# A change to a kernel

A Trainium2 kernel in raw Bass. Each change is traced through the code before it is run; then its result is given, and at the end why.

## The inputs

The reference program's inputs, by name, type and shape:

~~~text
x: float32 [4, 512, 256]
ctx_1024: float32 [4, 512, 256]
L0_xattn_Wq: float32 [256, 256]
L0_xattn_bq: float32 [256]
L0_xattn_Wk: float32 [256, 256]
L0_xattn_bk: float32 [256]
L0_xattn_Wv: float32 [256, 256]
L0_xattn_bv: float32 [256]
L0_xattn_Wo: float32 [256, 256]
L0_xattn_bo: float32 [256]
L0_ffn_gate_w: float32 [8, 256]
L0_ffn_gate_b: float32 [8]
L0_ffn_w0: float32 [8, 512, 256]
L0_ffn_b0: float32 [8, 512]
L0_ffn_w1: float32 [8, 512, 256]
L0_ffn_b1: float32 [8, 512]
L0_ffn_w2: float32 [8, 256, 512]
L0_ffn_b2: float32 [8, 256]
~~~

## The kernel

This version passes the check below. Parts that the changes do not touch are left out, as marked.

~~~python
from contextlib import ExitStack
import concourse.bass as bass
from concourse import mybir
P = 128
ALU = mybir.AluOpType
ACT = mybir.ActivationFunctionType
F32 = mybir.dt.float32
F32R = mybir.dt.float32r
BF16 = mybir.dt.bfloat16
I32 = mybir.dt.int32
U32 = mybir.dt.uint32
AX_X = mybir.AxisListType.X
B, L, D = 4, 512, 256
H, HD = 16, 16
E, FH = 8, 512
TOPK = 3
HALF = L // 2
DT = D // P
TILES = B * L // P
TPB = L // P
NPAIR = B * H
EPS = 1e-5
KINDS = 4
BLOCKS = (2 * B * L + E * (P - 1)) // P
RING = 3
BLOCKS_PAD = BLOCKS + 2
W01 = 2 * DT * FH
W2 = (FH // P) * D
BCOLS = 2 * FH + D
FAR = 4096.0
HOTS = 3
PAD = -3.0e38
C_FWD = 0
C_INV = C_FWD + 4 * 256
C_TABS = C_INV + KINDS * 256
C_ID = 0
C_IND = C_ID + P
C_TRI = C_IND + 16
C_ONE = C_TRI + P
C_IOTA = C_ONE + P
C_PART = C_IOTA + P
C_THR = C_PART + 1
C_TILE = C_THR + TILES
C_ROW = C_TILE + TILES
C_END = C_ROW + 1
def build(nc, x, ctx_in, wqkvo, bqk, bvo, gate_w, gate_b, w_01, w_2, b_ffn, tabs, const, out):
    with ExitStack() as ctx:
        def sem(name):
            return ctx.enter_context(nc.semaphore(name))
        KB16 = TILES * D * 4
        AT_WH, AT_WL, AT_W2 = 0, E * W01 * 4, 2 * E * W01 * 4
        AT_C, AT_F = AT_WH + E * W01 * 2, AT_WH + E * W01 * 2 + KB16
        AT_D, AT_E = AT_WL + E * W01 * 2, AT_WL + E * W01 * 2 + KB16
        AT_XS, AT_G = AT_W2, AT_W2 + KB16
        AT_B = AT_W2 + E * W2 * 4
        AT_TABS = AT_B + TILES * D * 4
        AT_WATT = AT_TABS + C_TABS * 4
        AT_RT = AT_WATT + 4 * DT * D * 4
        AT_BHOT = AT_RT + 12 * TILES * E * 4
        AT_CST = AT_BHOT + RING * P * 4
        AT_SMALL = (AT_CST + C_END * 4 + 31) // 32 * 32
        base = (nc.sbuf_base + 31) // 32 * 32
        def at(name, offset, shape, dt=F32):
            return nc.alloc_sbuf_tensor_at(name, shape, dt, offset=base + offset)
        small_at = [AT_SMALL]
        def small(name, shape, dt=F32):
            t = at(name, small_at[0], shape, dt)
            n = 4
            for m in shape[1:]:
                n *= m
            small_at[0] += (n + 31) // 32 * 32
            return t
# ... lines 73 to 81 left out
        before = cst[:, C_TRI:C_ONE]
        ones = cst[:, C_ONE:C_IOTA]
        iota = cst[:, C_IOTA:C_PART]
# ... lines 85 to 87 left out
        bias_row = cst[:, C_ROW:C_END]
# ... lines 89 to 93 left out
        v_bias = at("v_bias", AT_RT, [1, D])
# ... lines 95 to 107 left out
        HALF_E = DT * FH
        EARLY = 4
        EXPERTS = [*range(EARLY), 5, 4, 6, 7]
        HALVES = [2 * e + m for e in EXPERTS for m in range(2)]
        N_EARLY, N_MID = 2 * EARLY, 2 * EARLY + 2
        xn = buf_b[:, 0:TILES * D].rearrange("p (t d) -> p t d", d=D)
        v_spec = buf_b[:, 0:B * KINDS * D].rearrange("p (b k j) -> p b k j", b=B, k=KINDS)
# ... lines 115 to 129 left out
        W_ = L + 8
# ... lines 131 to 149 left out
        lg, lg2, m1, m2, cum_a, cum_b, tot, rank, rtmp, cand = (rt[:, n] for n in range(10))
# ... lines 151 to 160 left out
        NS = 2 * TILES
# ... lines 162 to 164 left out
        eb_t = at("eb_t", AT_WATT + 4096, [P, BLOCKS_PAD * E])[:, :]
        eb = small("eb", [P, BLOCKS_PAD])
        eb_i = small("eb_i", [P, BLOCKS_PAD], I32)
        e_hot = small("e_hot", [P, BLOCKS_PAD])
        idx_f = small("idx_f", [P, 3, BLOCKS])
        slot_gate = small("slot_gate", [P, BLOCKS_PAD])
        idx = small("idx", [P, 2, BLOCKS_PAD], I32)
        gate_t = at("gate_t", AT_WATT, [P, 1024])[:, :].rearrange("p (n c t) -> p n c t", n=2, c=DT * 2)
        bias_raw = buf_g[0:64, 1024:1024 + BCOLS]
        bias_hi = at("bias_hi", AT_G + 4 * (1024 + BCOLS), [64, BCOLS], F32R)
        gate_w_of = [small(f"gate_w_of{n}", [P, 1]) for n in range(RING)]
        sil = [at(f"sil{n}", o, [P, FH])[:, :]
               for n, o in enumerate((AT_RT + W2 * 4, AT_WATT + 2 * RING * D * 4, AT_B))]
        act_hi = at("act_hi", AT_B + RING * FH * 4, [P, FH // P, P], F32R)
# ... lines 179 to 187 left out
        xn2_dram = nc.dram_tensor("xn2_dram", [B * L, D], F32).ap()
        out_rows = out.rearrange("b l d -> (b l) d")
        ps = [ctx.enter_context(nc.psum_tensor(f"ps{n}", [P, 512], F32)) for n in range(8)]
        s_fwd, s_inv, s_zeros = sem("s_fwd"), sem("s_inv"), sem("s_zeros")
        s_cst, s_watt, s_small, s_fb = sem("s_cst"), sem("s_watt"), sem("s_small"), sem("s_fb")
        s_x = [sem(f"s_xin{b}") for b in range(B)]
        s_c = [sem(f"s_cin{b}") for b in range(B)]
# ... lines 195 to 197 left out
        s_fill, s_evac = sem("s_fill"), sem("s_evac")
# ... lines 199 to 203 left out
        s_yre, s_yim, s_vb = sem("s_yre"), sem("s_yim"), sem("s_vb")
        s_z, s_zc, s_zt, s_o, s_x1 = sem("s_z"), sem("s_zc"), sem("s_zt"), sem("s_o"), sem("s_x1")
        s_xn2, s_gt, s_gtc, s_lg = sem("s_xn2"), sem("s_gt"), sem("s_gtc"), sem("s_lg")
        s_m12, s_rexp, s_hot, s_rank = sem("s_m12"), sem("s_rexp"), sem("s_hot"), sem("s_rank")
        s_rowd, s_outd = sem("s_rowd"), sem("s_outd")
        s_slot, s_idxp, s_idx = sem("s_slot"), sem("s_idxp"), sem("s_idx")
        s_fbias, s_blkhot, s_tilehot = sem("s_fbias"), sem("s_blkhot"), sem("s_tilehot")
        s_gparts, s_gp, s_gs = sem("s_gparts"), sem("s_gp"), sem("s_gs")
        v_step, p_step = sem("v_step"), sem("p_step")
        s_raw = [sem(f"s_raw{e}") for e in range(E)]
        s_hi, s_lo, s_w2, s_xth = sem("s_hi"), sem("s_lo"), sem("s_w2"), sem("s_xth")
# ... lines 215 to 222 left out
        def chain(eng, step):
            n = [0]
            def link(ins):
                n[0] += 1
                ins.then_inc(step, 1)
                eng.wait_ge(step, n[0])
            return link
        N_C, N_X, N_QK = DT * B, 2 * DT * B, 4 * DT * B
        V_AHEAD = 2
        FILL_BANKS = [ps[n] for n in (0, 1, 2, 3, 6, 7)]
        NB = len(FILL_BANKS)
        FILLS = N_QK + 2 * B
        @block.sync
        def _(sp):
# ... lines 237 to 247 left out
            def raw_in(e):
                sp.dma_start(raw_w[:, e * W01:(e + 1) * W01], w_01[e]).then_inc(s_raw[e], 16)
# ... lines 250 to 263 left out
            for b in range(B + 1):
                if b < B:
                    sp.wait_ge(s_x1, 2 * (b + 1))
                    sp.dma_start(ov[b], xs[:, b * TPB:(b + 1) * TPB, :]).then_inc(s_outd, 16)
                if b:
# ... lines 269 to 277 left out
        def _(pool):
            link = chain(pool, p_step)
            def split_lo(k):
                pool.wait_ge(s_hi, k + 1)
                c = slice(HALVES[k] * HALF_E, (HALVES[k] + 1) * HALF_E)
                nc.gpsimd.tensor_tensor(wl[:, c], raw_w[:, c], wh[:, c].bitcast(F32), ALU.subtract).then_inc(s_lo, 1)
            for b in range(1, B):
                pool.wait_ge(s_c[b], 16)
                lo, hi = cs[:, b * TPB:b * TPB + 2, :], cs[:, b * TPB + 2:b * TPB + 4, :]
                nc.gpsimd.tensor_tensor(uv_c[:, b, 0], lo, hi, ALU.add).then_inc(s_uvc, 1)
                nc.gpsimd.tensor_tensor(uv_c[:, b, 1], lo, hi, ALU.subtract).then_inc(s_uvc, 1)
            pool.wait_ge(s_small, 16 * 5)
            nc.gpsimd.tensor_scalar(qk_bias[:, :, :], qk_bias[:, :, :], float(L), None, ALU.mult).then_inc(s_bias, 1)
            nc.gpsimd.tensor_scalar(v_bias[:, :], v_bias[:, :], float(L), None, ALU.mult).then_inc(s_bias, 1)
            for k in range(N_EARLY):
                split_lo(k)
            pool.wait_ge(s_xn, B)
            for t in range(TILES):
                nc.gpsimd.tensor_tensor(xs[:, t, :], xs[:, t, :], o_bias[:, :], ALU.add).then_inc(s_xbo, 1)
            def y_im(b):
                v = v_spec[:, b].rearrange("p (o r) (h e) -> p o r h e", o=2, e=HD)
                w = w_spec[:, :, b * H:(b + 1) * H].rearrange("p (o r) h -> p o r h", o=2)
                wim = w[:, :, 1, :].unsqueeze(3).broadcast_to([P, 2, H, HD])
                wre2 = w_re2[:, :, b * H:(b + 1) * H].unsqueeze(3).broadcast_to([P, 2, H, HD])
                t3 = y_tmp[2].rearrange("p (o h e) -> p o h e", o=2, e=HD)
                t4 = y_tmp[3].rearrange("p (o h e) -> p o h e", o=2, e=HD)
                yim = y_spec[b % 2].rearrange("p (o r) (h e) -> p o r h e", o=2, e=HD)[:, :, 1]
                for o in range(2):
                    nc.gpsimd.tensor_tensor(t3[:, o], v[:, o, 0], wim[:, o], ALU.mult)
                    ins = nc.gpsimd.tensor_tensor(t4[:, o], v[:, o, 1], wre2[:, o], ALU.mult)
                link(ins)
                if b >= 2:
                    pool.wait_ge(s_z, DT * (b - 1))
                for o in range(2):
                    ins = nc.gpsimd.tensor_tensor(yim[:, o], t3[:, o], t4[:, o], ALU.add)
                ins.then_inc(s_yim, 1)
                pool.wait_ge(s_yim, b + 1)
            def z_second(b):
                for jt in range(DT):
                    n = b * DT + jt
                    pool.wait_ge(s_zc, n + 1)
                    z = z_tmp[n % 4]
                    nc.gpsimd.tensor_tensor(zt[:, jt, b, HALF:L], z[:, 0:HALF], z[:, HALF:L],
                                            ALU.subtract).then_inc(s_zt2, 1)
            for k in range(N_EARLY, N_MID):
                split_lo(k)
            pool.wait_ge(s_wtab, 1)
            pool.wait_ge(s_vb, 1)
            y_im(0)
            for b in range(B):
                if b + 1 < B:
                    y_im(b + 1)
                z_second(b)
            for k in range(N_MID, 2 * E):
                split_lo(k)
            pool.wait_ge(s_blkhot, 1)
            for k in range(2):
                sl = slice(k * TILES, (k + 1) * TILES)
# ... lines 336 to 338 left out
            def gather(i):
                nc.gpsimd.indirect_dma_start(
                    out=xg[i % RING], out_offset=None, in_=xn2_dram,
                    in_offset=bass.IndirectOffsetOnAxis(idx[:, 0, i:i + 1], axis=0)).then_inc(s_xg[i % RING], 16)
            pool.wait_ge(s_idx, 1)
            pool.wait_ge(s_rowd, 16 * B)
            for i in range(RING):
                gather(i)
            pool.wait_ge(s_xtp, 1)
            gather(RING)
            pool.wait_ge(s_outd, 16 * B)
            pool.wait_ge(s_idx, 2)
            for i in range(BLOCKS):
                if i + RING + 1 < BLOCKS:
                    pool.wait_ge(s_xtp, i + 2)
                    gather(i + RING + 1)
                pool.wait_ge(s_yb, i + 1)
                if i:
                    pool.wait_ge(s_sc, 16 * i)
                nc.gpsimd.indirect_dma_start(
                    out=out_rows, out_offset=bass.IndirectOffsetOnAxis(idx[:, 1, i:i + 1], axis=0),
                    in_=yb[i % RING], in_offset=None, bounds_check=B * L - 1, oob_is_err=False,
                    compute_op=ALU.add).then_inc(s_sc, 16)
            pool.wait_ge(s_sc, 16 * BLOCKS)
        @block.scalar
        def _(act):
            act.dma_start(tab[:, 0:C_INV], tabs[:, 0:C_INV]).then_inc(s_fwd, 16)
            act.dma_start(qk_bias[:, :, :].rearrange("p n c -> p (n c)"), bqk).then_inc(s_small, 16)
            act.dma_start(v_bias[:, :], bvo[0:1, :]).then_inc(s_small, 16)
            act.dma_start(o_bias[:, :], bvo[1:2, :].broadcast_to([P, D])).then_inc(s_small, 16)
            act.dma_start(gw[:, :, :], gate_w.rearrange("(c p) e -> p c e", p=P)).then_inc(s_small, 16)
            act.dma_start(gb[:, :], gate_b.broadcast_to([P, E])).then_inc(s_small, 16)
            def copy(o, i):
                return nc.scalar.activation(o, i, ACT.Copy)
            def split_hi(k):
                act.wait_ge(s_raw[HALVES[k] // 2], 16)
                c = slice(HALVES[k] * HALF_E, (HALVES[k] + 1) * HALF_E)
                copy(wh[:, c], raw_w[:, c]).then_inc(s_hi, 1)
            def root(n):
                act.wait_ge(s_var, n + 1)
                b = n % B
                nc.scalar.activation(sd[:, b * TPB:(b + 1) * TPB], var[:, b * TPB:(b + 1) * TPB],
                                     ACT.Sqrt).then_inc(s_sd, 1)
            def norm(n, src, dst, done):
                b = n % B
                act.wait_ge(s_rstd, n + 1)
                for t in range(b * TPB, (b + 1) * TPB):
                    ins = nc.scalar.activation(dst[:, t, 0:D], src[:, t, :], ACT.Identity,
                                               scale=rstd[:, t:t + 1], bias=nmr[:, t:t + 1])
                ins.then_inc(done, 1)
            def evacuate(n):
                act.wait_ge(s_fill, n + 1)
                bank = FILL_BANKS[n % NB]
                if n < N_C:
                    dst = c_spec[:, n % DT, n // DT, :]
                elif n < N_X:
                    m = n - N_C
                    if m == 0:
                        act.wait_ge(s_uvc0, 2)
                        act.wait_ge(s_uvc, 2 * (B - 1))
                    dst = x_spec[:, m % DT, m // DT, :]
                elif n < N_QK:
                    b, m = divmod(n - N_X, 2 * DT)
                    if b == 0 and m == 0:
                        act.wait_ge(s_uvx, 2 * B)
                    if b >= 2 and m == 0:
                        act.wait_ge(s_used, b - 1)
                    dst = (k_spec, q_spec)[m // DT][b % 2][:, m % DT, :]
                else:
                    m = n - N_QK
                    dst = v_spec[:, m // 2, 2 * (m % 2):2 * (m % 2) + 2, :].rearrange("p k j -> p (k j)")
                copy(dst, bank[:, :]).then_inc(s_evac, 1)
            def warm_up(func, n):
                act.wait_ge(s_warm, n)
                nc.scalar.activation(warm[:, :], warm[:, :], func).then_inc(s_warm, 1)
# ... lines 414 to 429 left out
            act.wait_ge(s_heads, B)
            copy(pt[:, :, :].rearrange("p k n -> p (k n)"), ps[4][:, 0:KINDS * NPAIR]).then_inc(s_pt, 1)
            act.wait_ge(s_corr, 1)
            nc.scalar.activation(c_eo, ps[5][0:NPAIR, :], ACT.Copy, scale=1.0 / HD).then_inc(s_ceo, 1)
# ... lines 434 to 436 left out
            nc.scalar.activation(t_exp[0:NPAIR, 0:TOPK], top8[0:NPAIR, 0:TOPK], ACT.Exp,
                                 bias=t_neg[0:NPAIR, 0:1]).then_inc(s_exp, 1)
            warm_up(ACT.Sqrt, 2)
            for n in range(N_QK + V_AHEAD + 1, FILLS):
                evacuate(n)
                if n == FILLS - 3:
                    split_hi(N_EARLY)
            split_hi(N_EARLY + 1)
            act.wait_ge(s_wtr, 1)
            copy(w_t[:, :, :].rearrange("p c n -> p (c n)"), ps[5][:, 0:4 * NPAIR]).then_inc(s_wt, 1)
            act.wait_ge(s_wsp, 1)
            copy(w_spec[:, :, :].rearrange("p k n -> p (k n)"), ps[4][:, 0:KINDS * NPAIR]).then_inc(s_wse, 1)
            def z_out(b):
                for n in range(b * DT, (b + 1) * DT):
                    act.wait_ge(s_z, n + 1)
                    if n >= 4:
                        act.wait_ge(s_zt, n - 3)
                        act.wait_ge(s_zt2, n - 3)
                    copy(z_tmp[n % 4], ps[n % 4][:, :]).then_inc(s_zc, 1)
            def gate_out(b):
                for n in (2 * b, 2 * b + 1):
                    act.wait_ge(s_gt, n + 1)
                    if n >= 2:
                        act.wait_ge(s_lg, n - 1)
                    copy(gate_t[:, n % 2].rearrange("p c t -> p (c t)"), ps[n % 2][:, :]).then_inc(s_gtc, 1)
            for b in range(3):
                z_out(b)
            root(B)
# ... lines 465 to 488 left out
            def xt_out(i):
                act.wait_ge(s_xtp, i + 1)
                copy(xt_hi[:, :, :].rearrange("p c t -> p (c t)"), ps[4][:, 0:D]).then_inc(s_xth, 1)
            def expert(i):
                return act.value_load(eb_i[0:1, bass.ds(i, 1)], min_val=0, max_val=E - 1)
            def w2_high(i, e):
                if not (isinstance(i, int) and i == 0):
                    act.wait_ge(s_yp, i)
                copy(w2_hi[:, :], w2[:, bass.ds(e * W2, W2)]).then_inc(s_w2h, 1)
            def silu(i, n):
                act.wait_ge(s_h1, i + 1)
                nc.scalar.activation(sil[n], ps[0][:, :], ACT.Silu).then_inc(s_sil, 1)
            def act_high(i):
                act.wait_ge(s_atp, i + 1)
                copy(act_hi[:, :, :].rearrange("p c t -> p (c t)"), ps[5][:, :]).then_inc(s_ath, 1)
            def y_out(i, n):
                act.wait_ge(s_yp, i + 1)
                nc.scalar.activation(yb[n], ps[6][:, 0:D], ACT.Copy,
                                     scale=slot_gate[:, bass.ds(i, 1)]).then_inc(s_yb, 1)
# ... lines 508 to 513 left out
            def step(i, n, ahead=RING, reused=True):
                if ahead > 1:
                    silu(i + 1, (n + 1) % RING)
                act_high(i)
                if ahead > 2:
                    xt_out(i + 2)
                if ahead > 1:
                    w2_high(i + 1, expert(i + 1))
                if reused:
                    act.wait_ge(s_sc, 16 * (i + 1 - RING))
                y_out(i, n)
# ... lines 525 to 532 left out
        def _(dve):
            link = chain(dve, v_step)
            tt, ts = nc.vector.tensor_tensor, nc.vector.tensor_scalar
            def ln_stats(b, src):
                for t in range(b * TPB, (b + 1) * TPB):
                    ins = nc.vector.bn_stats(stats[:, t, :], src[:, t, :])
                link(ins)
                for t in range(b * TPB, (b + 1) * TPB):
                    ins = nc.vector.bn_aggr(moments[:, t, :], stats[:, t, :])
                link(ins)
                c = slice(b * TPB, (b + 1) * TPB)
                ts(var[:, c], moments[:, c, 1], EPS, None, ALU.add).then_inc(s_var, 1)
            def ln_scale(n):
                b = n % B
                c = slice(b * TPB, (b + 1) * TPB)
                dve.wait_ge(s_sd, n + 1)
                link(nc.vector.reciprocal(rstd[:, c], sd[:, c]))
                link(tt(ltmp[:, c], rstd[:, c], rstd[:, c], ALU.mult))
                link(tt(ltmp[:, c], ltmp[:, c], var[:, c], ALU.mult))
                link(ts(ltmp[:, c], ltmp[:, c], -0.5, 1.5, ALU.mult, ALU.add))
                link(tt(rstd[:, c], rstd[:, c], ltmp[:, c], ALU.mult))
                nc.vector.scalar_tensor_tensor(out=nmr[:, c], in0=moments[:, c, 0], scalar=-1.0,
                                               in1=rstd[:, c], op0=ALU.mult, op1=ALU.mult).then_inc(s_rstd, 1)
            def uv(b):
                dve.wait_ge(s_xn, b + 1)
                lo, hi = xn[:, b * TPB:b * TPB + 2, :], xn[:, b * TPB + 2:b * TPB + 4, :]
                tt(uv_x[:, b, 0], lo, hi, ALU.add).then_inc(s_uvx, 1)
                tt(uv_x[:, b, 1], lo, hi, ALU.subtract).then_inc(s_uvx, 1)
# ... lines 561 to 576 left out
            for b in range(B):
                dve.wait_ge(s_evac, N_X + 2 * DT * (b + 1))
                q, k = q_spec[b % 2], k_spec[b % 2]
                tt(q[:, :, 0], q[:, :, 0], qk_bias[:, 0, :], ALU.add)
# ... lines 581 to 607 left out
            link(nc.vector.max(top8[0:NPAIR, :], corr[:, 0:L]))
            ts(t_neg[0:NPAIR, 0:1], top8[0:NPAIR, 0:1], -1.0, None, ALU.mult).then_inc(s_neg, 1)
            link(nc.vector.tensor_copy(top3[0:NPAIR, 0:TOPK], top8[0:NPAIR, 0:TOPK]))
            link(nc.vector.match_replace(rest, top3[0:NPAIR, :], corr, 3.0e38))
# ... lines 612 to 616 left out
                                                op0=ALU.mult, op1=ALU.mult))
            tt(w_uv[:, 0:HALF], c_w[:, 0:HALF], c_w[:, HALF:L], ALU.add).then_inc(s_wuv, 1)
            tt(w_uv[:, HALF:L], c_w[:, 0:HALF], c_w[:, HALF:L], ALU.subtract).then_inc(s_wuv, 1)
            dve.wait_ge(s_evac, FILLS)
            for b in range(B):
                ins = tt(v_spec[0:1, b, 0, :], v_spec[0:1, b, 0, :], v_bias[:, :], ALU.add)
            ins.then_inc(s_vb, 1)
            dve.wait_ge(s_wse, 1)
            link(nc.vector.tensor_copy(w_re2[:, :, :],
                                       w_spec[:, :, :].rearrange("p (o r) n -> p o r n", o=2)[:, :, 0]))
            link(nc.vector.tensor_copy(w_re2[0:1, 0, :], w_spec[0:1, 1, :]))
            nc.vector.memset(w_spec[0:1, 1, :], 0.0).then_inc(s_wtab, 1)
            dve.wait_ge(s_wtab, 1)
            dve.wait_ge(s_vb, 1)
            def y_re(b):
                v = v_spec[:, b].rearrange("p (o r) (h e) -> p o r h e", o=2, e=HD)
                w = w_spec[:, :, b * H:(b + 1) * H].rearrange("p (o r) h -> p o r h", o=2)
                t1 = y_tmp[0].rearrange("p (o h e) -> p o h e", o=2, e=HD)
                t2 = y_tmp[1].rearrange("p (o h e) -> p o h e", o=2, e=HD)
                yre = y_spec[b % 2].rearrange("p (o r) (h e) -> p o r h e", o=2, e=HD)[:, :, 0]
                for o in range(2):
                    wre = w[:, o, 0, :].unsqueeze(2).broadcast_to([P, H, HD])
                    wim = w[:, o, 1, :].unsqueeze(2).broadcast_to([P, H, HD])
                    tt(t1[:, o], v[:, o, 0], wre, ALU.mult)
                    ins = tt(t2[:, o], v[:, o, 1], wim, ALU.mult)
                link(ins)
                if b >= 2:
                    dve.wait_ge(s_z, DT * (b - 1))
                for o in range(2):
                    ins = tt(yre[:, o], t1[:, o], t2[:, o], ALU.subtract)
                ins.then_inc(s_yre, 1)
                dve.wait_ge(s_yre, b + 1)
            def z_first(b):
                for jt in range(DT):
                    n = b * DT + jt
                    dve.wait_ge(s_zc, n + 1)
                    z = z_tmp[n % 4]
                    tt(zt[:, jt, b, 0:HALF], z[:, 0:HALF], z[:, HALF:L], ALU.add).then_inc(s_zt, 1)
            def residual(b):
                for m in range(2):
                    n = 2 * b + m
                    dve.wait_ge(s_o, n + 1)
                    v = xs[:, 2 * n:2 * n + 2, :].rearrange("p t d -> p (t d)")
                    tt(v, v, ps[4 + n % 4][:, :], ALU.add).then_inc(s_x1, 1)
                dve.wait_ge(s_x1, 2 * (b + 1))
                ln_stats(b, xs)
            dve.wait_ge(s_xbo, TILES)
            y_re(0)
            y_re(1)
            z_first(0)
            y_re(2)
            z_first(1)
            residual(0)
# ... lines 670 to 688 left out
            def bias_hot(i, n):
                ts(bhot[n][:, :], ones, e_hot[:, bass.ds(i, 1)], None, ALU.mult).then_inc(s_bh, 1)
            def xt_low(i):
                dve.wait_ge(s_xth, i + 1)
                tt(xt_lo[:, :, :].rearrange("p c t -> p (c t)"), ps[4][:, 0:D],
                   xt_hi[:, :, :].rearrange("p c t -> p (c t)").bitcast(F32), ALU.subtract).then_inc(s_xtc, 1)
            def gate(i, n):
                dve.wait_ge(s_sil, i + 1)
                dve.wait_ge(s_h0, i + 1)
                tt(sil[n], sil[n], ps[2][:, :], ALU.mult).then_inc(s_act, 1)
            def w2_low(i):
                e = dve.value_load(eb_i[0:1, bass.ds(i, 1)], min_val=0, max_val=E - 1)
                dve.wait_ge(s_w2h, i + 1)
                tt(w2_lo[:, :], w2[:, bass.ds(e * W2, W2)], w2_hi[:, :].bitcast(F32), ALU.subtract).then_inc(s_w2l, 1)
            def act_low(i):
                dve.wait_ge(s_ath, i + 1)
                tt(act_lo[:, :, :].rearrange("p c t -> p (c t)"), ps[5][:, :],
                   act_hi[:, :, :].rearrange("p c t -> p (c t)").bitcast(F32), ALU.subtract).then_inc(s_atl, 1)
            nc.vector.tensor_copy(iota_b[:, :], iota)
            nc.vector.tensor_copy(tile_b[:, :], tile_no)
            def te(a):
                return a.rearrange("p (t e) -> p t e", e=E)
            def over_e(a):
                return a.unsqueeze(2).broadcast_to([P, TILES, E])
            def over_t(a):
                return a.unsqueeze(1).broadcast_to([P, TILES, E])
            dve.wait_ge(s_lg, TILES // 2)
            link(tt(te(lg), te(ps[2][:, 0:TILES * E]), over_t(gb[:, :]), ALU.add))
            for src, mask, k in ((lg, m1, 0), (lg2, m2, 1)):
# ... lines 718 to 731 left out
            link(nc.vector.reciprocal(r16[:, 5, :], r16[:, 4, :]))
            link(tt(r16[:, 6, :], r16[:, 3, :], r16[:, 5, :], ALU.mult))
            dve.wait_ge(s_rank, 1)
            nc.vector.tensor_copy(rank, ps[3][:, 0:P])
            nc.vector.tensor_copy(tot, ps[3][:, P:2 * P])
            link(nc.vector.tensor_copy(cum_a, ps[3][:, P:2 * P]))
            src, dst = cum_a, cum_b
# ... lines 739 to 756 left out
                a, o = o, a
                sh *= 2
            ends = a
            eb3 = eb_t.rearrange("p (n e) -> p n e", e=E)
            tt(eb3, ends.unsqueeze(1).broadcast_to([P, BLOCKS_PAD, E]),
               iota[:, 0:BLOCKS_PAD].unsqueeze(2).broadcast_to([P, BLOCKS_PAD, E]), ALU.is_le)
            link(tt(r8[:, 3, :], ends, r8[:, 0, :], ALU.subtract))
            link(nc.vector.tensor_reduce(eb[:, :], eb3, AX_X, ALU.add))
            link(ts(eb[:, :], eb[:, :], float(E - 1), None, ALU.min))
            nc.vector.tensor_copy(eb_i[:, :], eb[:, :]).then_inc(s_slot, 1)
            ts(e_hot[:, :], eb[:, :], bias_row, None, ALU.is_equal).then_inc(s_slot, 1)
            link(tt(rank, rank, src, ALU.add))
            link(tt(rank, rank, tot, ALU.subtract))
            link(nc.vector.scalar_tensor_tensor(out=te(rank), in0=over_t(r8[:, 3, :]), scalar=float(P),
                                                in1=te(rank), op0=ALU.mult, op1=ALU.add))
# ... lines 772 to 780 left out
            tt(hot, slot_b[:, 0, :].unsqueeze(2).broadcast_to([P, NS, BLOCKS]),
               iota_b[:, 0:BLOCKS].unsqueeze(1).broadcast_to([P, NS, BLOCKS]), ALU.is_equal).then_inc(s_blkhot, 1)
            dve.wait_ge(s_blkhot, 1)
            ts(blk_hot[:, 0], hot, part_no, None, ALU.mult).then_inc(s_slot, 1)
            for k in range(2):
                sl = slice(k * TILES, (k + 1) * TILES)
                tt(pos_hot[:, sl, :], slot_b[:, 1, sl].unsqueeze(2).broadcast_to([P, TILES, P]),
                   iota_b[:, :].unsqueeze(1).broadcast_to([P, TILES, P]), ALU.is_equal).then_inc(s_slot, 1)
            nc.vector.memset(idx[:, :, BLOCKS:BLOCKS_PAD], 0)
            nc.vector.memset(slot_gate[:, BLOCKS:BLOCKS_PAD], 0)
            link(nc.vector.tensor_copy(g_part[:, 0, :], r16[:, 5:7, :].rearrange("p k t -> p (k t)")))
            link(tt(g_rest[:, :], r16[:, 5:7, :].rearrange("p k t -> p (k t)"), g_part[:, 0, :], ALU.subtract))
            link(nc.vector.tensor_copy(g_part[:, 1, :], g_rest[:, :]))
# ... lines 794 to 798 left out
            link(tt(idx_f[:, 0, :], idx_f[:, 0, :], idx_f[:, 2, :], ALU.add))
            ts(idx[:, 0, 0:BLOCKS], idx_f[:, 0, :], 0.0, None, ALU.max).then_inc(s_idx, 1)
            link(ts(idx_f[:, 1, :], idx_f[:, 0, :], 0.0, FAR, ALU.is_lt, ALU.mult))
            tt(idx[:, 1, 0:BLOCKS], idx_f[:, 1, :], idx_f[:, 0, :], ALU.add).then_inc(s_idx, 1)
            def gate_part(v):
                tt(blk_hot[:, v], hot, g_part[:, v, :].unsqueeze(2).broadcast_to([P, NS, BLOCKS]),
                   ALU.mult).then_inc(s_gparts, 1)
# ... lines 806 to 814 left out
            nc.vector.tensor_reduce(slot_gate[:, 0:BLOCKS],
                                    ps[3][:, 0:HOTS * BLOCKS].rearrange("p (v s) -> p s v", v=HOTS),
                                    AX_X, ALU.add).then_inc(s_gs, 1)
            w2_low(0)
            def step(i, n, ahead=RING):
                act_low(i)
                if ahead > 1:
                    gate(i + 1, (n + 1) % RING)
                if ahead > 2:
                    bias_hot(i + 2, (n + 2) % RING)
                    xt_low(i + 2)
                if ahead > 1:
                    w2_low(i + 1)
# ... lines 828 to 833 left out
        def _(pe):
            mm = nc.tensor.matmul
            fills = [0]
            def fill_start():
                if fills[0] >= NB:
                    pe.wait_ge(s_evac, fills[0] - NB + 1)
                bank = FILL_BANKS[fills[0] % NB]
                fills[0] += 1
                return bank
            def spectra(uv, ready, first_apart):
                for b in range(B):
# ... lines 845 to 848 left out
                    for dt in range(DT):
# ... lines 850 to 854 left out
                        ins.then_inc(s_fill, 1)
            def keep_warm(count, bank, rows=cst[:, 0:512]):
                for _ in range(count):
                    mm(bank[:, :], rows[:, 0:P], rows, start=True, stop=True)
# ... lines 859 to 864 left out
            def heads(b):
                for r in range(2):
                    for jt in range(DT):
                        pe.wait_ge(s_prod, 2 * DT * b + DT * r + jt + 1)
                        for o in range(2):
                            k = 2 * o + r
                            dst = ps[4][:, k * NPAIR + b * H + jt * 8:k * NPAIR + b * H + jt * 8 + 8]
                            ins = mm(dst, prod[b % 2][:, jt, k, :], head_sum[:, 0:8], start=True, stop=True)
                ins.then_inc(s_heads, 1)
            pe.wait_ge(s_evac, N_X)
            pe.wait_ge(s_cst, 16)
            for b in range(B):
# ... lines 877 to 883 left out
                if b:
                    heads(b - 1)
            def values(n):
                b, o = divmod(n, 2)
                bank = fill_start()
                for r in range(2):
                    k = 2 * o + r
                    for dt in range(DT):
                        ins = mm(bank[:, r * 256:(r + 1) * 256], c_spec[:, dt, b, k * P:(k + 1) * P],
                                 wv[:, dt, :], start=(dt == 0), stop=(dt == DT - 1))
                ins.then_inc(s_fill, 1)
# ... lines 895 to 901 left out
                    ins = mm(ps[5][0:NPAIR, o * 256:(o + 1) * 256], pt[:, 2 * o + r, :], inv[:, 2 * o + r, :],
                             start=(r == 0), stop=(r == 1))
            ins.then_inc(s_corr, 1)
            for n in range(V_AHEAD, 2 * B):
                values(n)
            pe.wait_ge(s_wuv, 2)
            for c in range(4):
                ins = nc.tensor.transpose(ps[5][:, c * NPAIR:(c + 1) * NPAIR], w_uv[:, c * P:(c + 1) * P],
                                          ident[0:NPAIR, 0:NPAIR])
            ins.then_inc(s_wtr, 1)
            pe.wait_ge(s_wt, 1)
            for k in range(KINDS):
                o, r = divmod(k, 2)
                for c in range(2):
                    ins = mm(ps[4][:, k * NPAIR:(k + 1) * NPAIR], fwd[:, o, c, r * P:(r + 1) * P],
                             w_t[:, 2 * o + c, :], start=(c == 0), stop=(c == 1))
            ins.then_inc(s_wsp, 1)
            keep_warm(5, ps[6])
            def back(b):
                pe.wait_ge(s_yre, b + 1)
                pe.wait_ge(s_yim, b + 1)
                for jt in range(DT):
                    n = b * DT + jt
                    if n >= 4:
                        pe.wait_ge(s_zc, n - 3)
                    for o in range(2):
                        for r in range(2):
                            ins = mm(ps[n % 4][:, o * 256:(o + 1) * 256],
                                     y_spec[b % 2][:, 2 * o + r, jt * P:(jt + 1) * P], inv[:, 2 * o + r, :],
                                     start=(r == 0), stop=(r == 1))
                    ins.then_inc(s_z, 1)
            def out_proj(b):
                pe.wait_ge(s_zt, DT * (b + 1))
                pe.wait_ge(s_zt2, DT * (b + 1))
                for m in range(2):
# ... lines 937 to 939 left out
                    if n >= 4:
                        pe.wait_ge(s_x1, n - 3)
                    for t in range(2):
                        for jt in range(DT):
# ... lines 944 to 952 left out
            def gate_rows(n):
                pe.wait_ge(s_gtc, n + 1)
                for t in range(2):
                    for c in range(DT):
                        ins = mm(ps[2][:, (2 * n + t) * E:(2 * n + t + 1) * E], gate_t[:, n % 2, t * DT + c, :],
                                 gw[:, c, :], start=(c == 0), stop=(c == DT - 1))
                ins.then_inc(s_lg, 1)
            pe.wait_ge(s_zc, DT * B)
            pe.wait_ge(s_small, 16 * 5)
            for n in range(TILES // 2):
                pe.wait_ge(s_xn2, n // 2 + 1)
                if n >= 2:
                    pe.wait_ge(s_gtc, n - 1)
                for t in range(2):
                    for c in range(DT):
                        ins = nc.tensor.transpose(ps[n % 2][:, (t * DT + c) * P:(t * DT + c + 1) * P],
                                                  xn2[:, 2 * n + t, c * P:(c + 1) * P], ident)
                ins.then_inc(s_gt, 1)
                if n:
                    gate_rows(n - 1)
            gate_rows(TILES // 2 - 1)
            pe.wait_ge(s_hot, 1)
            mm(ps[3][:, 0:P], before, cand, start=True, stop=True)
            mm(ps[3][:, P:2 * P], ones, cand, start=True, stop=True).then_inc(s_rank, 1)
            pe.wait_ge(s_slot, 2)
            keep_warm(2, ps[7])
            for n in range(NS):
                if n % TILES == 0:
                    pe.wait_ge(s_slot, 4 + n // TILES)
                    pe.wait_ge(s_tilehot, 1 + n // TILES)
                ins = mm(ps[3][:, 0:2 * BLOCKS], pos_hot[:, n, :], blk_hot[:, 0:2, n, :],
                         start=(n == 0), stop=(n == NS - 1))
            ins.then_inc(s_idxp, 1)
            def slot_gates():
                pe.wait_ge(s_gparts, HOTS)
                for n in range(NS):
                    ins = mm(ps[3][:, 0:HOTS * BLOCKS], pos_hot[:, n, :], blk_hot[:, :, n, :],
                             start=(n == 0), stop=(n == NS - 1))
                ins.then_inc(s_gp, 1)
            def xt_in(i, n, rows):
                pe.wait_ge(s_xg[n], rows)
                if not (isinstance(i, int) and i == 0):
                    pe.wait_ge(s_xtc, i)
                for c in range(DT):
                    ins = nc.tensor.transpose(ps[4][:, c * P:(c + 1) * P], xg[n][:, c * P:(c + 1) * P], ident)
                ins.then_inc(s_xtp, 1)
            def hidden(half, n, bank, e, done):
                mm(bank[:, :], bhot[n][:, :], f_bias[:, half * FH:(half + 1) * FH], start=True, stop=False)
                for c in range(DT):
                    cols = bass.ds(e * W01 + (half * DT + c) * FH, FH)
                    mm(bank[:, :], xt_hi[:, c, :], wl[:, cols], start=False, stop=False)
                    mm(bank[:, :], xt_hi[:, c, :], wh[:, cols], start=False, stop=False)
                    ins = mm(bank[:, :], xt_lo[:, c, :], wh[:, cols], start=False, stop=(c == DT - 1))
                ins.then_inc(done, 1)
            def act_in(i, n):
                pe.wait_ge(s_act, i + 1)
                for c in range(FH // P):
                    ins = nc.tensor.transpose(ps[5][:, c * P:(c + 1) * P], sil[n][:, c * P:(c + 1) * P], ident)
                ins.then_inc(s_atp, 1)
            def y_in(i, n):
                if not (isinstance(i, int) and i == 0):
                    pe.wait_ge(s_yb, i)
                mm(ps[6][:, 0:D], bhot[n][:, :], f_bias[:, 2 * FH:BCOLS], start=True, stop=False)
                pe.wait_ge(s_atl, i + 1)
                pe.wait_ge(s_w2l, i + 1)
                for c in range(FH // P):
                    cols = slice(c * D, (c + 1) * D)
                    mm(ps[6][:, 0:D], act_hi[:, c, :], w2_lo[:, cols], start=False, stop=False)
                    mm(ps[6][:, 0:D], act_hi[:, c, :], w2_hi[:, cols], start=False, stop=False)
                    ins = mm(ps[6][:, 0:D], act_lo[:, c, :], w2_hi[:, cols], start=False, stop=(c == FH // P - 1))
                ins.then_inc(s_yp, 1)
            def expert(i):
                return pe.value_load(eb_i[0:1, bass.ds(i, 1)], min_val=0, max_val=E - 1)
            def h1_part(i, n, e):
                pe.wait_ge(s_bh, i + 1)
                pe.wait_ge(s_xtc, i + 1)
                if not (isinstance(i, int) and i == 0):
                    pe.wait_ge(s_sil, i)
                hidden(1, n, ps[0], e, s_h1)
            def h0_part(i, n, e):
                if not (isinstance(i, int) and i == 0):
                    pe.wait_ge(s_act, i)
                hidden(0, n, ps[2], e, s_h0)
            def step(i, n, turn, ahead=RING):
                m, k = (n + 1) % RING, (n + 2) % RING
                if ahead > 1:
                    e = expert(i + 1)
                    h1_part(i + 1, m, e)
                act_in(i, n)
                if ahead > 1:
                    h0_part(i + 1, m, e)
                if ahead > 2:
                    xt_in(i + 2, k, 16 * (turn + (2 if n + 2 >= RING else 1)))
                y_in(i, n)
            keep_warm(3, ps[7])
            xt_in(0, 0, 16)
            pe.wait_ge(s_lo, 2 * E)
            e = expert(0)
            h1_part(0, 0, e)
# ... lines 1052 to 1061 left out
_OUTS = [((B, L, D), "float32")]
# ... lines 1063 to 1091 left out
def kernel(**inputs):
# ... lines 1093 to 1097 left out
    def rows(w):
        return w.T.reshape(-1, P, w.shape[0]).transpose(1, 0, 2).reshape(P, -1)
# ... lines 1100 to 1113 left out
    for name, arr in arrays.items():
        arr = _np.ascontiguousarray(arr)
        feed[f"in_{name}"] = arr
        args.append(nc.dram_tensor(f"in_{name}", arr.shape, _mybir.dt.from_np(arr.dtype), kind="ExternalInput").ap())
    for i, (shape, dtype) in enumerate(_OUTS):
        args.append(nc.dram_tensor(f"out_{i}", shape, _mybir.dt.from_np(_np.dtype(dtype)), kind="ExternalOutput").ap())
# ... lines 1120 to 1123 left out
~~~

## The check

Each version is built for the chip and then run in the instruction-level simulator with its race detector on. The run must end, and the outputs must be finite and agree with the reference within bounds. A version can fail by a data race, a semaphore race, a deadlock, NaN or inf, wrong values, a read of memory that it has not written, or a refusal by the build. The simulator fills memory that was never written with NaN and refuses most reads of bytes that still belong to an earlier tile. The race detector takes semaphore waits and drains, with what follows from them, as order. Queue order serves between TensorE's matmuls and transposes, except in the row-tile case below; on another engine it does not order a compute instruction's write after an earlier compute instruction's read, whatever the distance. It also counts as data races, when nothing orders them, two engines on one PSUM bank and 32-partition quadrant, reads included; two matmuls from different row tiles of one tiling mode into one bank and quadrant; and two Pool instructions in which different Q7 cores both read or both write the same 16 partitions, the cores being counted from each operand's start partition. A wait on an engine's compute instruction covers its earlier compute instructions. Most reads of SBUF or PSUM bytes last written under another tensor's name are refused, padding included.

## Change 1, to the kernel above

~~~diff
--- before.py
+++ after.py
@@ -169,10 +169,10 @@
         idx_f = small("idx_f", [P, 3, BLOCKS])
         slot_gate = small("slot_gate", [P, BLOCKS_PAD])
         idx = small("idx", [P, 2, BLOCKS_PAD], I32)
-        gate_t = at("gate_t", AT_WATT, [P, 1024])[:, :].rearrange("p (n c t) -> p n c t", n=2, c=DT * 2)
+        GT = 4
+        gate_t = at("gate_t", AT_WATT, [P, GT * 2 * D])[:, :].rearrange("p (n c t) -> p n c t", n=GT, c=DT * 2)
         bias_raw = buf_g[0:64, 1024:1024 + BCOLS]
         bias_hi = at("bias_hi", AT_G + 4 * (1024 + BCOLS), [64, BCOLS], F32R)
-        gate_w_of = [small(f"gate_w_of{n}", [P, 1]) for n in range(RING)]
         sil = [at(f"sil{n}", o, [P, FH])[:, :]
                for n, o in enumerate((AT_RT + W2 * 4, AT_WATT + 2 * RING * D * 4, AT_B))]
         act_hi = at("act_hi", AT_B + RING * FH * 4, [P, FH // P, P], F32R)
@@ -188,6 +188,7 @@
         xn2_dram = nc.dram_tensor("xn2_dram", [B * L, D], F32).ap()
         out_rows = out.rearrange("b l d -> (b l) d")
         ps = [ctx.enter_context(nc.psum_tensor(f"ps{n}", [P, 512], F32)) for n in range(8)]
+        gate_bank = [ps[n] for n in (0, 1, 3, 4)]
         s_fwd, s_inv, s_zeros = sem("s_fwd"), sem("s_inv"), sem("s_zeros")
         s_cst, s_watt, s_small, s_fb = sem("s_cst"), sem("s_watt"), sem("s_small"), sem("s_fb")
         s_x = [sem(f"s_xin{b}") for b in range(B)]
@@ -208,6 +209,7 @@
         s_rowd, s_outd = sem("s_rowd"), sem("s_outd")
         s_slot, s_idxp, s_idx = sem("s_slot"), sem("s_idxp"), sem("s_idx")
         s_fbias, s_blkhot, s_tilehot = sem("s_fbias"), sem("s_blkhot"), sem("s_tilehot")
+        s_eb = sem("s_eb")
         s_gparts, s_gp, s_gs = sem("s_gparts"), sem("s_gp"), sem("s_gs")
         v_step, p_step = sem("v_step"), sem("p_step")
         s_raw = [sem(f"s_raw{e}") for e in range(E)]
@@ -295,6 +297,7 @@
             for t in range(TILES):
                 nc.gpsimd.tensor_tensor(xs[:, t, :], xs[:, t, :], o_bias[:, :], ALU.add).then_inc(s_xbo, 1)
             def y_im(b):
+                pool.wait_ge(s_vb, b + 1)
                 v = v_spec[:, b].rearrange("p (o r) (h e) -> p o r h e", o=2, e=HD)
                 w = w_spec[:, :, b * H:(b + 1) * H].rearrange("p (o r) h -> p o r h", o=2)
                 wim = w[:, :, 1, :].unsqueeze(3).broadcast_to([P, 2, H, HD])
@@ -319,16 +322,13 @@
                     z = z_tmp[n % 4]
                     nc.gpsimd.tensor_tensor(zt[:, jt, b, HALF:L], z[:, 0:HALF], z[:, HALF:L],
                                             ALU.subtract).then_inc(s_zt2, 1)
-            for k in range(N_EARLY, N_MID):
-                split_lo(k)
             pool.wait_ge(s_wtab, 1)
-            pool.wait_ge(s_vb, 1)
             y_im(0)
             for b in range(B):
                 if b + 1 < B:
                     y_im(b + 1)
                 z_second(b)
-            for k in range(N_MID, 2 * E):
+            for k in range(N_EARLY, 2 * E):
                 split_lo(k)
             pool.wait_ge(s_blkhot, 1)
             for k in range(2):
@@ -437,15 +437,17 @@
             nc.scalar.activation(t_exp[0:NPAIR, 0:TOPK], top8[0:NPAIR, 0:TOPK], ACT.Exp,
                                  bias=t_neg[0:NPAIR, 0:1]).then_inc(s_exp, 1)
             warm_up(ACT.Sqrt, 2)
-            for n in range(N_QK + V_AHEAD + 1, FILLS):
-                evacuate(n)
-                if n == FILLS - 3:
-                    split_hi(N_EARLY)
-            split_hi(N_EARLY + 1)
+            for n in range(V_AHEAD + 1, V_AHEAD + 3):
+                evacuate(N_QK + n)
             act.wait_ge(s_wtr, 1)
             copy(w_t[:, :, :].rearrange("p c n -> p (c n)"), ps[5][:, 0:4 * NPAIR]).then_inc(s_wt, 1)
+            evacuate(N_QK + V_AHEAD + 3)
             act.wait_ge(s_wsp, 1)
             copy(w_spec[:, :, :].rearrange("p k n -> p (k n)"), ps[4][:, 0:KINDS * NPAIR]).then_inc(s_wse, 1)
+            for n in range(V_AHEAD + 4, 2 * B):
+                evacuate(N_QK + n)
+            for k in range(N_EARLY, N_MID):
+                split_hi(k)
             def z_out(b):
                 for n in range(b * DT, (b + 1) * DT):
                     act.wait_ge(s_z, n + 1)
@@ -456,9 +458,9 @@
             def gate_out(b):
                 for n in (2 * b, 2 * b + 1):
                     act.wait_ge(s_gt, n + 1)
-                    if n >= 2:
-                        act.wait_ge(s_lg, n - 1)
-                    copy(gate_t[:, n % 2].rearrange("p c t -> p (c t)"), ps[n % 2][:, :]).then_inc(s_gtc, 1)
+                    if n >= GT:
+                        act.wait_ge(s_lg, n - GT + 1)
+                    copy(gate_t[:, n % GT].rearrange("p c t -> p (c t)"), gate_bank[n % GT][:, :]).then_inc(s_gtc, 1)
             for b in range(3):
                 z_out(b)
             root(B)
@@ -617,18 +619,19 @@
                                                 op0=ALU.mult, op1=ALU.mult))
             tt(w_uv[:, 0:HALF], c_w[:, 0:HALF], c_w[:, HALF:L], ALU.add).then_inc(s_wuv, 1)
             tt(w_uv[:, HALF:L], c_w[:, 0:HALF], c_w[:, HALF:L], ALU.subtract).then_inc(s_wuv, 1)
-            dve.wait_ge(s_evac, FILLS)
-            for b in range(B):
-                ins = tt(v_spec[0:1, b, 0, :], v_spec[0:1, b, 0, :], v_bias[:, :], ALU.add)
-            ins.then_inc(s_vb, 1)
+            def value_bias(b):
+                dve.wait_ge(s_evac, N_QK + 2 * (b + 1))
+                tt(v_spec[0:1, b, 0, :], v_spec[0:1, b, 0, :], v_bias[:, :], ALU.add).then_inc(s_vb, 1)
+            value_bias(0)
+            value_bias(1)
             dve.wait_ge(s_wse, 1)
             link(nc.vector.tensor_copy(w_re2[:, :, :],
                                        w_spec[:, :, :].rearrange("p (o r) n -> p o r n", o=2)[:, :, 0]))
             link(nc.vector.tensor_copy(w_re2[0:1, 0, :], w_spec[0:1, 1, :]))
             nc.vector.memset(w_spec[0:1, 1, :], 0.0).then_inc(s_wtab, 1)
             dve.wait_ge(s_wtab, 1)
-            dve.wait_ge(s_vb, 1)
             def y_re(b):
+                dve.wait_ge(s_vb, b + 1)
                 v = v_spec[:, b].rearrange("p (o r) (h e) -> p o r h e", o=2, e=HD)
                 w = w_spec[:, :, b * H:(b + 1) * H].rearrange("p (o r) h -> p o r h", o=2)
                 t1 = y_tmp[0].rearrange("p (o h e) -> p o h e", o=2, e=HD)
@@ -663,6 +666,8 @@
             dve.wait_ge(s_xbo, TILES)
             y_re(0)
             y_re(1)
+            value_bias(2)
+            value_bias(3)
             z_first(0)
             y_re(2)
             z_first(1)
@@ -732,7 +737,6 @@
             link(nc.vector.reciprocal(r16[:, 5, :], r16[:, 4, :]))
             link(tt(r16[:, 6, :], r16[:, 3, :], r16[:, 5, :], ALU.mult))
             dve.wait_ge(s_rank, 1)
-            nc.vector.tensor_copy(rank, ps[3][:, 0:P])
             nc.vector.tensor_copy(tot, ps[3][:, P:2 * P])
             link(nc.vector.tensor_copy(cum_a, ps[3][:, P:2 * P]))
             src, dst = cum_a, cum_b
@@ -757,15 +761,8 @@
                 a, o = o, a
                 sh *= 2
             ends = a
-            eb3 = eb_t.rearrange("p (n e) -> p n e", e=E)
-            tt(eb3, ends.unsqueeze(1).broadcast_to([P, BLOCKS_PAD, E]),
-               iota[:, 0:BLOCKS_PAD].unsqueeze(2).broadcast_to([P, BLOCKS_PAD, E]), ALU.is_le)
             link(tt(r8[:, 3, :], ends, r8[:, 0, :], ALU.subtract))
-            link(nc.vector.tensor_reduce(eb[:, :], eb3, AX_X, ALU.add))
-            link(ts(eb[:, :], eb[:, :], float(E - 1), None, ALU.min))
-            nc.vector.tensor_copy(eb_i[:, :], eb[:, :]).then_inc(s_slot, 1)
-            ts(e_hot[:, :], eb[:, :], bias_row, None, ALU.is_equal).then_inc(s_slot, 1)
-            link(tt(rank, rank, src, ALU.add))
+            link(tt(rank, ps[3][:, 0:P], src, ALU.add))
             link(tt(rank, rank, tot, ALU.subtract))
             link(nc.vector.scalar_tensor_tensor(out=te(rank), in0=over_t(r8[:, 3, :]), scalar=float(P),
                                                 in1=te(rank), op0=ALU.mult, op1=ALU.add))
@@ -786,7 +783,15 @@
                 sl = slice(k * TILES, (k + 1) * TILES)
                 tt(pos_hot[:, sl, :], slot_b[:, 1, sl].unsqueeze(2).broadcast_to([P, TILES, P]),
                    iota_b[:, :].unsqueeze(1).broadcast_to([P, TILES, P]), ALU.is_equal).then_inc(s_slot, 1)
+            eb3 = eb_t.rearrange("p (n e) -> p n e", e=E)
+            link(tt(eb3, ends.unsqueeze(1).broadcast_to([P, BLOCKS_PAD, E]),
+                    iota[:, 0:BLOCKS_PAD].unsqueeze(2).broadcast_to([P, BLOCKS_PAD, E]), ALU.is_le))
+            link(nc.vector.tensor_reduce(eb[:, :], eb3, AX_X, ALU.add))
+            link(ts(eb[:, :], eb[:, :], float(E - 1), None, ALU.min))
+            nc.vector.tensor_copy(eb_i[:, :], eb[:, :]).then_inc(s_eb, 1)
+            ts(e_hot[:, :], eb[:, :], bias_row, None, ALU.is_equal).then_inc(s_eb, 1)
             nc.vector.memset(idx[:, :, BLOCKS:BLOCKS_PAD], 0)
+            dve.wait_ge(s_eb, 2)
             nc.vector.memset(slot_gate[:, BLOCKS:BLOCKS_PAD], 0)
             link(nc.vector.tensor_copy(g_part[:, 0, :], r16[:, 5:7, :].rearrange("p k t -> p (k t)")))
             link(tt(g_rest[:, :], r16[:, 5:7, :].rearrange("p k t -> p (k t)"), g_part[:, 0, :], ALU.subtract))
@@ -902,13 +907,14 @@
                     ins = mm(ps[5][0:NPAIR, o * 256:(o + 1) * 256], pt[:, 2 * o + r, :], inv[:, 2 * o + r, :],
                              start=(r == 0), stop=(r == 1))
             ins.then_inc(s_corr, 1)
-            for n in range(V_AHEAD, 2 * B):
+            for n in range(V_AHEAD, V_AHEAD + 3):
                 values(n)
             pe.wait_ge(s_wuv, 2)
             for c in range(4):
                 ins = nc.tensor.transpose(ps[5][:, c * NPAIR:(c + 1) * NPAIR], w_uv[:, c * P:(c + 1) * P],
                                           ident[0:NPAIR, 0:NPAIR])
             ins.then_inc(s_wtr, 1)
+            values(V_AHEAD + 3)
             pe.wait_ge(s_wt, 1)
             for k in range(KINDS):
                 o, r = divmod(k, 2)
@@ -916,7 +922,9 @@
                     ins = mm(ps[4][:, k * NPAIR:(k + 1) * NPAIR], fwd[:, o, c, r * P:(r + 1) * P],
                              w_t[:, 2 * o + c, :], start=(c == 0), stop=(c == 1))
             ins.then_inc(s_wsp, 1)
-            keep_warm(5, ps[6])
+            for n in range(V_AHEAD + 4, 2 * B):
+                values(n)
+            pe.wait_ge(s_evac, FILLS)
             def back(b):
                 pe.wait_ge(s_yre, b + 1)
                 pe.wait_ge(s_yim, b + 1)
@@ -954,31 +962,34 @@
                 pe.wait_ge(s_gtc, n + 1)
                 for t in range(2):
                     for c in range(DT):
-                        ins = mm(ps[2][:, (2 * n + t) * E:(2 * n + t + 1) * E], gate_t[:, n % 2, t * DT + c, :],
+                        ins = mm(ps[2][:, (2 * n + t) * E:(2 * n + t + 1) * E], gate_t[:, n % GT, t * DT + c, :],
                                  gw[:, c, :], start=(c == 0), stop=(c == DT - 1))
                 ins.then_inc(s_lg, 1)
             pe.wait_ge(s_zc, DT * B)
             pe.wait_ge(s_small, 16 * 5)
             for n in range(TILES // 2):
                 pe.wait_ge(s_xn2, n // 2 + 1)
-                if n >= 2:
-                    pe.wait_ge(s_gtc, n - 1)
+                if n == 3:
+                    pe.wait_ge(s_x1, 5)
+                if n >= GT:
+                    pe.wait_ge(s_gtc, n - GT + 1)
                 for t in range(2):
                     for c in range(DT):
-                        ins = nc.tensor.transpose(ps[n % 2][:, (t * DT + c) * P:(t * DT + c + 1) * P],
+                        ins = nc.tensor.transpose(gate_bank[n % GT][:, (t * DT + c) * P:(t * DT + c + 1) * P],
                                                   xn2[:, 2 * n + t, c * P:(c + 1) * P], ident)
                 ins.then_inc(s_gt, 1)
-                if n:
-                    gate_rows(n - 1)
-            gate_rows(TILES // 2 - 1)
+                if n >= 2:
+                    gate_rows(n - 2)
+            for n in range(TILES // 2 - 2, TILES // 2):
+                gate_rows(n)
             pe.wait_ge(s_hot, 1)
             mm(ps[3][:, 0:P], before, cand, start=True, stop=True)
             mm(ps[3][:, P:2 * P], ones, cand, start=True, stop=True).then_inc(s_rank, 1)
-            pe.wait_ge(s_slot, 2)
+            pe.wait_ge(s_blkhot, 1)
             keep_warm(2, ps[7])
             for n in range(NS):
                 if n % TILES == 0:
-                    pe.wait_ge(s_slot, 4 + n // TILES)
+                    pe.wait_ge(s_slot, 2 + n // TILES)
                     pe.wait_ge(s_tilehot, 1 + n // TILES)
                 ins = mm(ps[3][:, 0:2 * BLOCKS], pos_hot[:, n, :], blk_hot[:, 0:2, n, :],
                          start=(n == 0), stop=(n == NS - 1))
@@ -1045,6 +1056,7 @@
                     xt_in(i + 2, k, 16 * (turn + (2 if n + 2 >= RING else 1)))
                 y_in(i, n)
             keep_warm(3, ps[7])
+            pe.wait_ge(s_eb, 2)
             xt_in(0, 0, 16)
             pe.wait_ge(s_lo, 2 * E)
             e = expert(0)
~~~

### Trace

1. Hunks in the diff's order.
 - `gate_t` goes from 2 to `GT = 4` slots at AT_WATT; `gate_w_of` is dropped.
 - `gate_bank` is ps0, ps1, ps3, ps4. `s_eb` is new.
 - Pool: `y_im(b)` waits `s_vb` b+1; halves k = 8, 9 of `split_lo` move behind the z work.
 - ACT: value evacuations interleave with the `w_t` and `w_spec` copies; `split_hi(8)` and `split_hi(9)` come after all of them; `gate_out` uses four slots.
 - DVE: `value_bias(b)` per batch; `rank` is read straight from ps3; the `eb` block moves behind `pos_hot`.
 - PE: `values` is split around the w transposes; `keep_warm(5, ps[6])` becomes `pe.wait_ge(s_evac, FILLS)`; the gate loop is four deep; `s_slot` thresholds and an `s_eb` wait change.

2. Space of `gate_t`. It is GT*2*D = 2048 floats, 8192 bytes. AT_RT follows AT_WATT by 4*DT*D*4 = 8192 bytes, so it ends exactly there. Slots of 2048 bytes: 0–1 as before, 2 at 4096, 3 at 6144. The new half covers, among others, `eb_t` (BLOCKS = 5112//128 = 39, BLOCKS_PAD = 41, 41*8*4 = 1312 bytes from 4096), the later half of the attention weights and `sil[1]` at 6144.

3. Are the value and output weights still needed when slots 2 and 3 are written? ACT's copy for n = 2 follows `act.wait_ge(s_gt, 3)`, which PE raises after transposes behind `pe.wait_ge(s_zc, DT * B)`. Values and all `out_proj` calls precede that loop in PE's program: the loop's n = 6 needs `s_xn2` 4, hence `out_proj(3)`, and nothing after the loop issues one. The Trainium skill's TensorE page states that matmuls start and complete in program order, and by the check a wait on an engine's compute instruction covers its earlier compute instructions. The weight reads are ordered before the overwrites.

4. `eb_t` against `gate_t`: DVE writes `eb3` after `dve.wait_ge(s_lg, TILES // 2)`, which is 8. `s_lg` 8 comes from `gate_rows(7)`, the last reader of `gate_t`. The reduce reads only bytes `eb3` wrote. Later gathers into `gate_t`'s first half follow `s_idx` 1, raised by DVE after the linked reduce. `sil[1]` comes after `s_h1`, later still.

5. Gate loop by hand. n = 0 goes to ps0 and n = 1 to ps1. n = 2 goes to ps3, whose last z reader was n = 7, covered by `s_zc` 8; then `gate_rows(0)` waits `s_gtc` 1. n = 3 waits `s_x1` 5, then writes ps4. `residual` reads ps[4 + n % 4], so ps4 belongs to n = 0 and n = 4; the fifth increment is n = 4's read. n = 4 waits `s_gtc` 1, reuses ps0 and runs `gate_rows(2)`. n = 7 waits `s_gtc` 4, then runs `gate_rows(5)`; the tail runs 6 and 7. ACT's copy n = 4 waits `s_lg` 1, given at n = 2; n = 7 waits `s_lg` 4, given at n = 5 by `gate_rows(3)`. Slots and banks both hold.

6. Can `pe.wait_ge(s_x1, 5)` deadlock? It needs `residual(2)` on DVE, hence `out_proj(2)`, already issued. DVE may stand in `ln_scale` for batches 0 and 1 first, needing `root` on ACT. ACT can block in `gate_out(0)`, which needs only `s_gt` 2, raised before n = 3. `gate_out(1)` needs `s_xn2` 2 through PE, so roots and norms of batches 0 and 1 have to run without it; batch 2's root comes after `residual(2)` in any case. No cycle appears.

7. Value fills. N_QK = 32, FILLS = 40. Fills 32..39 use ps2, ps3, ps6, ps7, ps0, ps1, ps2, ps3. The old ACT loop started at 35, so 34 is evacuated in an earlier unseen line. New ACT: 35, 36, `w_t`, 37, `w_spec`, 38, 39. New PE: values 2, 3, 4, transposes, value 5, w matmuls, values 6, 7. `s_fill` 36 and 37 come from values 3 and 4, before PE waits on `s_wuv`; 38 comes before PE waits `s_wt`, while ACT's `w_t` copy precedes its evacuation of 37. Value 7 waits `s_evac` 34. All satisfiable.

8. `back(0)` writes ps0, holding fill 36, and `s_yre` 1 no longer implies every evacuation. The added `pe.wait_ge(s_evac, FILLS)` covers ps0 to ps3. The removed `keep_warm` had no increment.

9. `value_bias`: b = 0 waits 34, b = 1 waits 36, b = 2 waits 38, b = 3 waits 40, and v_spec[b] is made by m = 2b and 2b+1. DVE's waits for 38 and 40 stand after `y_re(1)`, before `z_first(0)`; ACT reaches them after `s_wse` with PE needing nothing more of DVE. `y_re(2)` waits `s_vb` 3, `y_re(3)` waits 4, and Pool does the same per batch. `v_bias` lies under `rt`; the later `lg` write follows the wait on `s_vb` 4, so that write after read is ordered. The `s_bias` wait on DVE is in lines left out; no pool event lay in the old evacuations from 35 on that the new ones lack.

10. Early `y_re(0)`, `y_re(1)` and `y_im` now write `y_tmp` and `y_spec` while values 6 and 7 may still read `c_spec[:, dt, 3]`. Do those buffers share bytes? Their placement is in lines left out (115 to 149). This stays open; nothing printed shows an overlap.

11. Moved splits. `split_hi(8)` and `split_hi(9)` now follow evacuation 39, later than before, so expert 5's bytes are freer. `split_lo(8)` and `split_lo(9)` wait `s_hi` 9 and 10, which ACT issues before `z_out`. PE needs `s_lo` 16 only in the expert phase. SP's raw loads are left out.

12. `rank`: `tt(rank, ps[3][:, 0:P], src, ALU.add)` has one PSUM input, which the Trainium skill's PSUM page allows on VectorE. ps3 must keep its data until then. PE's next ps3 matmul follows `s_blkhot` and `s_slot` 2, raised later by DVE; `keep_warm` writes ps7. `s_rank` was waited for above. That read is safe.

13. `s_slot`: `blk_hot[:, 0]` is now 1 and the `pos_hot` halves are 2 and 3. PE waits `2 + n // TILES`, so 2 and then 3. The old 3, 4, 5 against 4, 5 is the same shift.

14. `eb` move. `ends` must survive, in a row of a ping-pong; the printed lines between write `r8[:, 3, :]`, `rank`, `hot`, `blk_hot` and `pos_hot`, and 772 to 780 are unseen. The `eb3` write is linked before the reduce, the reduce and the min are linked, and the last two raise `s_eb`. DVE waits `s_eb` 2 before `bias_hot` and `w2_low(0)`. PE waits `s_eb` 2 before `expert(0)`.

15. ACT also reads `eb_i` in `expert(i)`, and no `s_eb` wait is added there. If ACT first passes `xt_out(0)`, `s_xtp` 1 comes from `xt_in(0)`, which stands after PE's `s_eb` 2, so the read is ordered. The calling line is left out; an unseen wait on `s_slot` would have lost its meaning. `gate_w_of` has no printed user.

16. Weighing. Every printed count, bank and slot agrees. The open points are steps 10 and 15, both in unseen lines. The riskiest new access is the transpose of n = 3 into ps4, closed by `pe.wait_ge(s_x1, 5)`. The forecast is a pass; a data race on `eb_i` or `c_spec` would be the first failure otherwise.

Verdict before the run: it passes the check (chance of passing: 71 in 100).

### Result

The version passed the check.

## Why change 1 passed

A near version failed with a data race:

~~~text
PsumBankConflict: PSUM bank conflict (core 0): PE WRITE(ps4) and the earlier DVE READ(ps4) both use PSUM bank 4, partitions 0-31, and nothing orders them: the earlier instruction is DVE instruction #216 and engine PE is only synchronized with DVE instructions through #215.
Prior Instruction I-1523 : DVE TensorTensor wait:S[s_o]>=5 out=[dt.float32@xs_64_set+2048:[[4096, 128], [1, 512]]] in=[dt.float32@xs_64_set+2048:[[4096, 128], [1, 512]], dt.float32@ps4_set:[[512, 128], [1, 512]]] op=AluOpType.add  update:S[s_x1]++1
[cut]
~~~

From that version to this one:

~~~diff
--- before.py
+++ after.py
@@ -970,4 +970,6 @@
             for n in range(TILES // 2):
                 pe.wait_ge(s_xn2, n // 2 + 1)
+                if n == 3:
+                    pe.wait_ge(s_x1, 5)
                 if n >= GT:
                     pe.wait_ge(s_gtc, n - GT + 1)
@@ -977,8 +979,6 @@
                                                   xn2[:, 2 * n + t, c * P:(c + 1) * P], ident)
                 ins.then_inc(s_gt, 1)
-                if n % 2:
-                    if n > 1:
-                        gate_rows(n - 3)
-                        gate_rows(n - 2)
+                if n >= 2:
+                    gate_rows(n - 2)
             for n in range(TILES // 2 - 2, TILES // 2):
                 gate_rows(n)
~~~

The easiest place to break is the second new gate bank, ps4. With `gate_bank = [ps[n] for n in (0, 1, 3, 4)]`, the transposes of n = 3 write ps4. `residual` reads `ps[4 + n % 4]`, so residual n = 0 and n = 4 read that same bank, and n = 4 comes from `residual(2)`.

PE's other wait before the transposes in iteration n = 3 is `pe.wait_ge(s_xn2, n // 2 + 1)`, which is 2 and does not wait for batch 2. The printed wait in `out_proj`, `pe.wait_ge(s_x1, n - 3)`, reaches 4 at n = 7, so it covers only the reads up to residual n = 3. The line that closes it is `if n == 3: pe.wait_ge(s_x1, 5)`: the fifth increment of `s_x1` is raised by the n = 4 read itself. The later ps4 use at n = 7 waits `s_gtc` 4.

The near version lacks that wait. Its message names the pair: PE's write to ps4 against DVE #216, which waits `s_o` >= 5 and updates `s_x1`, with PE synchronized only through #215.

The deciding rule, that two engines on one bank and quadrant need an order, reads included, is in the check; the Trainium skill's PSUM page states that hazard for the chip as well. The present version was not run on a chip.

The trace in hindsight. Step 5 decided it: it found that ps4 belongs to residual n = 0 and n = 4 and that the fifth `s_x1` covers n = 4's read.

Step 9 is false in one place: "DVE's waits for 38 and 40 ... ACT reaches them after `s_wse`". Count 38 comes from `evacuate(N_QK + V_AHEAD + 3)`, fill 37, which stands before `act.wait_ge(s_wsp, 1)`; only 39 and 40 follow the `s_wse` copy. No deadlock hangs on it.

The pass settles, in the simulator, the open doubts of steps 10 and 15: no race on `c_spec` or `eb_i` was reported. Steps 3, 10, 14 and 15 rested partly on left-out lines.

To carry over. When a rotation gains PSUM banks, list every other engine's last read of each added bank and check that the writer's waits reach that very read; here the existing `s_xn2` wait of the loop stopped a batch short.
